# A change to a kernel

A Trainium2 kernel in raw Bass. Each change is traced through the code before it is run; then its result is given, and at the end why.

## The inputs

From the reference program:

~~~python
kernel_name = 'mk_sandwich_d1_jaxref_r8_2fe901'
~~~

The reference program's inputs, by name, type and shape:

~~~text
L0_attn_x: float32 [1, 2048, 128]
L0_attn_Wq: float32 [128, 128]
L0_attn_Wk: float32 [128, 128]
L0_attn_Wv: float32 [128, 128]
L0_attn_gq: float32 [8]
L0_attn_gk: float32 [8]
L0_attn_Wo: float32 [128, 128]
L0_attn_bo: float32 [128]
L0_attn_ln_w: float32 [128]
L0_attn_ln_b: float32 [128]
L0_ffn_ln_gamma: float32 [128]
L0_ffn_ln_beta: float32 [128]
L0_ffn_router_w: float32 [128, 8]
L0_ffn_gate_up_w: float32 [8, 128, 1024]
L0_ffn_down_w: float32 [8, 512, 128]
L0_ffn_shared_gate_up_w: float32 [128, 256]
L0_ffn_shared_down_w: float32 [128, 128]
~~~

## The kernel

This version passes the check below. Parts that the changes do not touch are left out, as marked.

~~~python
from contextlib import ExitStack
import concourse.bass as bass
from concourse import mybir
P = 128
T = 2048
D = 128
H = 16
HD = D // H
SLOTS = 4
G = 4
NG = H // G
TB = 512
SUB = TB // P
NB = T // TB
ST = T // P
E = 8
F = 512
FC = F // P
NQKV = 3 * D + H
NT = 15
NU = NT + 1
WE = 2 * F + FC * D
GS, DS = 3, 5
ROUNDS = NG * ST
LAG = 3
# ... lines 26 to 34 left out
ALU = mybir.AluOpType
ACT = mybir.ActivationFunctionType
AX_X = mybir.AxisListType.X
LOW_SLOT, HIGH_AGAIN, LOW_AGAIN = (1, 2), (2, 1), (3, 3)
C_ID, C_MA, C_MB, C_IO = 0, P, 2 * P, 3 * P
C_FULL, C_UPTO, C_TILE = C_IO + E, C_IO + E + SUB, C_IO + E + SUB + E * E
V_LNW, V_LNB, V_GAM, V_BET, V_GQ, V_GK, V_BO = 0, 1, 2, 3, 4, 5, 5 + HD
V_GROW, V_BROW = V_BO + D, V_BO + 2 * D
NCONST, NVEC = C_TILE + NT, 5 + HD + 3 * D
K_IDENT, K_UNDER, K_ONES = 0, P, 2 * P
# ... lines 45 to 54 stand in the diff
MAX_ROUND, BOUND_ROUND, SCALE_ROUND, SPLIT_ROUND = 17, 26, 29, 33
PROLOGUE = [("tokens", 0), ("project", 0), ("square", 0), ("tokens", 1), ("project", 1), ("high", 0),
            ("square", 1), ("turn", 0), ("tokens", 2), ("rounds", 1), ("high", 1), ("project", 2),
            ("square", 2), ("turn", 1), ("tokens", 3), ("rounds", 1), ("high", 2), ("project", 3), ("rounds", 1),
            ("square", 3), ("turn", 2), ("rounds", 2), ("high", 3), ("rounds", 3), ("turn", 3)]
WIDE_FROM = 9
def score_pair(n):
    return (n - 2 * WIDE_FROM) % 3 if n >= 2 * WIDE_FROM else n % 2
def scores_before(n):
    return max([m + 1 for m in range(max(n - 40, 0), n) if score_pair(m) == score_pair(n)], default=0)
PARTS = [(u, part) for u in range(1, NU) for part in (0, 1, 2)] + [(u, 1) for u in range(NU, NU + LAG)]
CARRIED_PARTS = PARTS[LAST_PART + 1 - FIRST_PART:]
def parts_in(i, k):
    parts = [(i - 1, *CARRIED_PARTS[n])
             for n, at in enumerate(CARRIED) if at == k and i > 1]
    parts += [(i, 0, part) for part, at in SHARED_PARTS.items() if at == k]
# ... lines 71 to 73 left out
def build(nc, x, wqkv, vecs, consts, ident16, wo, router, gu, down, out):
    ctx = ExitStack()
    with ctx:
        def sb(name, shape, dt=F32):
            return ctx.enter_context(nc.sbuf_tensor(name, shape, dt))
        def sem(name):
            return ctx.enter_context(nc.semaphore(name))
# ... lines 81 to 85 left out
        hid_hi = sb("hid_hi", [P, LAG, TB], F16)
        hid_lo = sb("hid_lo", [P, LAG, TB], F16)
        vg = sb("vg", [P, ST, H, HD])
        qT = sb("qT", [P, NG, TB], F16)
        coll = sb("coll", [P, NG, TB])
# ... lines 91 to 102 left out
        gu_ring = sb("gu_ring", [P, GS, 4 * F], F16)
        dn_ring = sb("dn_ring", [P, DS, 2 * FC * D], F16)
# ... lines 105 to 139 left out
        over = sb("over", [P, NT, E])
        tilef = sb("tilef", [P, NT])
        tile_e = sb("tile_e", [P, 2, NT], I32)
# ... lines 143 to 150 left out
        y_out = work[:, 14 * TB:14 * TB + NT * D].rearrange("p (n d) -> p n d", d=D)
        xg = work[:, 18 * TB:18 * TB + NT * D].bitcast(F16).rearrange("p (n d) -> p n d", d=2 * D)
# ... lines 153 to 160 left out
        gu_more = [kT_rows[:, n * 4 * F:(n + 1) * 4 * F] for n in range(4)] + [res_rows[:, n * 4 * F:(n + 1) * 4 * F] for n in (2, 3)]
        dn_more = [vg_rows[:, n * 2 * FC * D:(n + 1) * 2 * FC * D] for n in range(4)]
        NQK = 2 * SUB * H
        with ExitStack() as pro_ctx:
            def scratch(name, shape, dt=F32):
                return pro_ctx.enter_context(nc.sbuf_tensor(name, shape, dt))
# ... lines 167 to 177 left out
        raw = [m.rearrange("p (s n) -> p s n", s=SUB)
               for m in (pwork[:, TB:TB + SUB * NQKV], coll[:].rearrange("p g t -> p (g t)")[:, 0:SUB * NQKV])]
# ... lines 180 to 188 left out
        xs_dram = nc.dram_tensor("xs_dram", (NT * P, 2 * D), F16).ap()
        ys_dram = [nc.dram_tensor(f"ys_dram{n}", (NT * P, D), F32).ap() for n in (0, 1)]
        S = ctx.enter_context(nc.psum_tensor("S", [P, G, TB], F32))
        AV = ctx.enter_context(nc.psum_tensor("AV", [P, TB], F32))
        GB = ctx.enter_context(nc.psum_tensor("GB", [P, TB], F32))
        UO = ctx.enter_context(nc.psum_tensor("UO", [P, 2, TB], F32))
        UB, OB = UO[:, 0, :], UO[:, 1, :]
# ... lines 196 to 214 left out
        weights_saved = [sem(f"weights_saved{n}") for n in range(GS)]
        mask_ready = sem("mask_ready")
        rank_mm = sem("rank_mm")
        slot_ready = sem("slot_ready")
        tile_ready = sem("tile_ready")
        row_ready = sem("row_ready")
        scattered = sem("scattered")
        tiles_in = [sem(f"tiles_in{n}") for n in range(3)]
        tile_mm = sem("tile_mm")
        tile_turned = sem("tile_turned")
        gu_loaded = [sem(f"gu_loaded{n}") for n in range(GS)]
        dn_loaded = [sem(f"dn_loaded{n}") for n in range(DS)]
# ... lines 227 to 233 stand in the diff
        h_ready = sem("h_ready")
        hT_mm = sem("hT_mm")
        hT_ready = sem("hT_ready")
        qkv_mm = sem("qkv_mm")
        raw_ready = sem("raw_ready")
        sq_ready = sem("sq_ready")
        unit_ready = sem("unit_ready")
        hi_ready = sem("hi_ready")
        lo_ready = sem("lo_ready")
        repeated = sem("repeated")
# ... lines 244 to 256 left out
        proj_read = sem("proj_read")
        place_ready = sem("place_ready")
# ... lines 259 to 264 left out
        gate_mm = sem("gate_mm")
        up_mm = sem("up_mm")
        gate_clipped = sem("gate_clipped")
        prod_ready = sem("prod_ready")
        sg_ready = sem("sg_ready")
        hid_ready = sem("hid_ready")
        hid_high = sem("hid_high")
        hid_split = sem("hid_split")
        down_mm = sem("down_mm")
        out_ready = sem("out_ready")
# ... lines 275 to 310 stand in the diff
            return min(u + 2, NT)
        def tile_group(t):
            return 0 if t < 2 else 1 if t < 8 else 2
        def scale(n):
            return scl[:, n:n + 1]
        def score_banks(i, k, half):
            pair = score_pair(2 * (i * ROUNDS + k) + half)
            return UO[:] if pair == 2 else S[:, 2 * pair:2 * pair + 2, :]
        def turned_bank(b, n):
            dst = (q_out if b else qT[:]) if n < 2 else kT[:, :, b * TB:(b + 1) * TB]
            return dst[:, 2 * (n % 2):2 * (n % 2) + 2, :], (UB, OB)[n % 2].bitcast(F16).rearrange("p (g t) -> p g t", g=2)
        def rsqrt(link, v, y, t, halves=(0, 1)):
# ... lines 323 to 346 left out
        def wait(eng, s, value):
            if not isinstance(value, int) or value > 0:
                eng.wait_ge(s, value)
        block = ctx.enter_context(nc.Block())
        @block.sync
        def _(sp):
# ... lines 353 to 361 left out
            sp.dma_start(xs_dram.rearrange("(n p) d -> p n d", p=P),
                         gu_ring[:].rearrange("p n d -> p (n d)")[:, 0:NT * 2 * D].rearrange("p (n d) -> p n d", d=2 * D)).then_inc(xs_cleared, 16)
# ... lines 364 to 369 left out
                sp.dma_start(qT[:, g, :], q_dram[i + 1, :, g, :]).then_inc(q_staged[g], 16)
            def residual(i):
                wait(sp, out_ready, i - 2)
                sp.dma_start(x1[i % 2], x[:, (i - 1) * SUB:i * SUB, :]).then_inc(in_x1, 16)
            def save_weights(e):
                sp.wait_ge(weights_split, e + 1)
                sp.dma_start(gu_dram[e], gu_ring[:, e % GS, :]).then_inc(weights_saved[e % GS], 16)
                sp.dma_start(dn_dram[e], dn_ring[:, e % GS, :]).then_inc(weights_saved[e % GS], 16)
            def load_weights(i, t):
# ... lines 379 to 388 stand in the diff
                t0, t1 = ((0, 2), (2, 8), (8, NT))[n]
                if n == 0:
                    sp.wait_ge(scattered, i * 2 * SUB * 16)
                    wait(sp, tile_mm, (i - 1) * NT)
                sp.dma_start(xg[:, t0:t1, :], xs_dram[t0 * P:t1 * P, :].rearrange("(n p) d -> p n d", p=P)).then_inc(tiles_in[n], 16)
            def save_y(i, t):
# ... lines 395 to 401 stand in the diff
            def experts(i, attention):
# ... lines 403 to 418 stand in the diff
                for t in range(3):
                    load_weights(i, t)
                    if i > 1:
                        save_y(i - 1, NT - 5 + t)
                if i > 1:
                    save_y(i - 1, NT - 2)
                load_tiles(i, 0)
                if i > 1:
                    save_y(i - 1, NT - 1)
                load_tiles(i, 1)
                load_tiles(i, 2)
                for t in range(3, NT):
                    while attention and (staged + 1) * ST < FIRST_PART + 3 * (t - 3) + 2:
                        stage(i, staged)
                        staged += 1
# ... lines 434 to 442 stand in the diff
            stage(0, 0)
            sp.wait_ge(bound_ready, 1)
            sp.dma_start(bound_dram.rearrange("(p n) -> p n", n=3), bound[:]).then_inc(bound_saved, 16)
            sp.wait_ge(bound_saved, 16)
            sp.dma_start(bounds[:], bound_dram.partition_broadcast(P)).then_inc(in_bounds, 16)
            stage(0, 1)
            for e in range(E):
                save_weights(e)
            stage(0, 2)
# ... lines 452 to 454 left out
            for n in range(GS):
                sp.wait_ge(weights_saved[n], len(range(n, E, GS)) * 32)
# ... lines 457 to 460 left out
            save_result(NB - 1)
            save_result(NB)
# ... lines 463 to 466 left out
        def _(pool):
            nc.gpsimd.memset(gu_ring[:].rearrange("p n d -> p (n d)")[:, 0:NT * 2 * D], 0.0).then_inc(cleared, 1)
# ... lines 469 to 474 left out
            def scatter(i, pairs):
                if pairs[0] == 0:
                    pool.wait_ge(slot_ready, i)
                    pool.wait_ge(row_ready, i * 2)
                    if i == 1:
                        pool.wait_ge(xs_cleared, 16)
                    for n in range(3):
                        wait(pool, tiles_in[n], (i - 1) * 16)
                for n in pairs:
                    nc.gpsimd.indirect_dma_start(
                        xs_dram, bass.IndirectOffsetOnAxis(ap=slot[:, i % 2, n:n + 1], axis=0),
# ... lines 486 to 492 stand in the diff
                        wait(pool, out_ready, i - 1)
                for n in pairs:
                    nc.gpsimd.indirect_dma_start(
                        (y_last if late(i) else y_tok)[:, n // SUB, n % SUB, :], None, ys_dram[i % 2],
                        bass.IndirectOffsetOnAxis(ap=slot[:, i % 2, n:n + 1], axis=0)).then_inc(y_gathered[i % 2], 16)
            def product(i, u):
                n = (i - 1) * NU + u
                pool.wait_ge(prod_ready, n + 1)
                pool.wait_ge(sg_ready, n + 1)
# ... lines 502 to 504 left out
            for i in range(1, NB + 1):
                if i == 1:
                    scatter(i, range(8))
                elif late(i):
                    scatter(i, range(8))
                    product(i - 1, NU - 2)
                    product(i - 1, NU - 1)
                else:
                    scatter(i, (0, 1, 2, 3))
                    product(i - 1, NU - 2)
                    scatter(i, (4, 5, 6, 7))
# ... lines 516 to 523 stand in the diff
        @block.scalar
        def _(act):
            for dst, src in ((const_sb, consts), (vec_sb, vecs), (id16, ident16)):
                act.dma_start(dst[:], src).then_inc(in_const, 16)
            act.wait_ge(setup, 1)
            nc.scalar.activation(twt[:, 0, 0, 0:1], sig_bias[:], ACT.Sigmoid).then_inc(act_warm, 1)
            def transposed(b):
                act.wait_ge(hT_mm, b + 1)
                wait(act, qkv_mm, b * SUB)
                nc.scalar.activation(hT, UB, ACT.Copy).then_inc(hT_ready, 1)
            def project(b):
                if b >= 2:
                    act.wait_ge(lo_ready, 2 * b - 2)
                for j in range(SUB):
                    act.wait_ge(qkv_mm, b * SUB + j + 1)
                    nc.scalar.activation(raw[b % 2][:, j, :], (GB, OB)[j % 2][:, 0:NQKV], ACT.Copy).then_inc(raw_ready, 1)
# ... lines 540 to 553 left out
            def silu(i, c):
                n = (i - 1) * NU + c
                act.wait_ge(gate_clipped, n + 1)
                if n >= 2:
                    act.wait_ge(hid_ready, n - 1)
                nc.scalar.activation(sg[c % 2], gate_c[c % 2], ACT.Sigmoid, scale=scale(S_SIG)).then_inc(sg_ready, 1)
            def tile_copied(i, t):
                act.wait_ge(tile_mm, (i - 1) * NT + t + 1)
                act.wait_ge(up_mm, (i - 1) * NU + t - 1 if t >= 3 else (i - 2) * NU + t + NT - 1)
                nc.scalar.activation(xT[:, t % 3, :], tile_bank(i, t), ACT.Copy).then_inc(tile_turned, 1)
            def hidden_high(i, c):
                n = (i - 1) * NU + c
                act.wait_ge(hid_ready, n + 1)
                if n >= LAG:
                    act.wait_ge(down_mm, n - LAG + 1)
                nc.scalar.activation(hid_hi[:, n % LAG], hid[c % 2], ACT.Copy).then_inc(hid_high, 1)
            def top_weights(i):
                act.wait_ge(diff_ready, i)
                nc.scalar.activation(twt[:, i % 2, 0, :], tdiff[:], ACT.Sigmoid, scale=-1.0).then_inc(twt_ready, 1)
                nc.scalar.activation(twt[:, i % 2, 1, :], tdiff[:], ACT.Sigmoid).then_inc(twt_ready, 1)
            def sigmoids(i, k):
                for half in (0, 1):
                    act.wait_ge(score_mm, i * 2 * ROUNDS + 2 * k + half + 1)
                    nc.scalar.activation(
                        res[:, k % 2, 2 * half:2 * half + 2, :].rearrange("p h t -> p (h t)"),
                        score_banks(i, k, half).rearrange("p h t -> p (h t)"), ACT.Sigmoid,
                        bias=-SHARP * THRESH, scale=SHARP / (QK_SCALE * QK_SCALE)).then_inc(sig_done, 1)
            def rounds(i, experts, first=0):
                for k in range(first, ROUNDS):
                    sigmoids(i, k)
                    if experts:
                        if k == ROUTE_ROUND:
                            top_weights(i)
                        for j, u, part in parts_in(i, k):
                            if part == 0:
# ... lines 589 to 603 left out
            for u, part in CARRIED_PARTS:
                if part == 0:
                    silu(NB - 1, u)
            for u in range(NU + 1):
                if u < NU:
                    silu(NB, u)
                if u == 0:
                    hidden_high(NB - 1, NU - 2)
                    hidden_high(NB - 1, NU - 1)
# ... lines 613 to 617 left out
        def _(pe):
            pe.wait_ge(in_qkv, 16)
            pe.wait_ge(in_const, 3 * 16)
            def turn_hidden(b, turned):
                pe.wait_ge(h_ready, b * SUB + SUB)
                wait(pe, qk_copied, 4 * turned)
                wait(pe, hT_ready, b)
                for j in range(SUB):
                    mm = nc.tensor.transpose(UB[:, j * P:(j + 1) * P], tok[:, j, :], ident)
                mm.then_inc(hT_mm, 1)
            def project_qkv(b, turned):
# ... lines 629 to 631 left out
                wait(pe, qk_copied, 4 * turned)
                for j in range(SUB):
                    wait(pe, raw_ready, max(b * SUB + j - 1, 0))
                    bank, h, n = (GB, OB)[j % 2], hT[:, j * P:(j + 1) * P], 2 * D + H
# ... lines 636 to 638 left out
            def turn_qk(b, projected, tokens):
# ... lines 640 to 642 left out
                for n in range(4):
# ... lines 644 to 647 left out
                    bank = (UB, OB)[n % 2][:].bitcast(F16)
                    for gg in (0, 1):
                        for j in range(SUB):
                            first = j * H + (2 * (n % 2) + gg) * G
                            mm = nc.tensor.transpose(
                                bank[:, gg * TB + j * P:gg * TB + (j + 1) * P],
                                split[:, n // 2, first:first + G, :, :].rearrange("p n s d -> p (n s d)"), id16[:, K_IDENT:K_IDENT + P])
                    mm.then_inc(qk_tr, 1)
            def scores(i, k):
# ... lines 657 to 659 left out
                elif s == 0:
                    pe.wait_ge(q_staged[g], i * 16)
                for j in range(G):
                    if j % 2 == 0:
                        wait(pe, sig_done, scores_before(2 * (i * ROUNDS + k) + j // 2))
# ... lines 665 to 671 left out
            def values(i, k):
                g, s = k // ST, k % ST
                if s == 0:
                    wait(pe, coll_ready, i * NG + g)
                if i == 0:
                    pe.wait_ge(vg_ready, s // SUB + 1)
                for j in range(G):
                    if j % 2 == 0:
                        pe.wait_ge(sig_done, i * 2 * ROUNDS + 2 * k + j // 2 + 1)
                    mm = nc.tensor.matmul(AV[32 * j:32 * j + HD, :], vg[:, s, G * g + j, :], res[:, k % 2, j, :],
                                          start=s == 0, stop=s == ST - 1)
                mm.then_inc(av_mm, 1)
            def gate_rows(i, g, readers):
                free(readers)
                if i == 0 and g == 0:
                    pe.wait_ge(setup, 7)
                nc.tensor.matmul(GB[:], gm_a[:], qT[:, g, :], start=True, stop=False)
                nc.tensor.matmul(GB[:], gm_b[:], qT[:, g, :], start=False, stop=True).then_inc(gateb_mm, 1)
            def project_first(i, g, readers):
                if g == 0:
                    free(readers)
# ... lines 693 to 695 left out
                for j in range(SUB):
                    nc.tensor.matmul(GB[:, j * D:(j + 1) * D], coll[:, g, j * P:(j + 1) * P], wo_sb[:, g, :],
                                     start=g == 0 and j == 0, stop=False)
            def project_last(i):
                pe.wait_ge(coll_ready, i * NG)
                for j in range(SUB):
                    mm = nc.tensor.matmul(GB[:, j * D:(j + 1) * D], coll[:, NG - 1, j * P:(j + 1) * P], wo_sb[:, NG - 1, :],
                                          start=False, stop=j == SUB - 1)
                mm.then_inc(proj_mm, 1)
            def turn_tokens(i):
                pe.wait_ge(n2_ready, i)
                for j in range(SUB):
                    mm = nc.tensor.transpose(GB[:, j * P:(j + 1) * P], tok[:, j, :], ident)
                mm.then_inc(n2_mm, 1)
            def route(i):
                pe.wait_ge(xn_ready, i * 3 - 2)
                for j in range(SUB):
                    mm = nc.tensor.matmul(GB[:, j * E:(j + 1) * E], xnT[:, j * P:(j + 1) * P], rws[:], start=True, stop=True)
                mm.then_inc(router_mm, 1)
            def free(readers):
                for s, value in readers:
                    wait(pe, s, value)
            def rank(i, readers):
                free(readers)
                pe.wait_ge(mask_ready, i)
                under, ones = id16[:, K_UNDER:K_UNDER + P], id16[:, K_ONES:K_ONES + P]
                for j in range(SUB):
                    for m in range(j + 1):
                        nc.tensor.matmul(GB[:, j * E:(j + 1) * E], under if m == j else ones, mask[:, m, :], start=m == 0, stop=m == j)
                for m in range(SUB):
                    mm = nc.tensor.matmul(GB[:, SUB * E:(SUB + 1) * E], ones, mask[:, m, :], start=m == 0, stop=m == SUB - 1)
                mm.then_inc(rank_mm, 1)
            def turn_tile(i, t):
                pe.wait_ge(tiles_in[tile_group(t)], i * 16)
                if t >= 2 and late(i):
                    pe.wait_ge(tile_turned, (i - 1) * NT + t - 1)
# ... lines 732 to 734 left out
            def three_passes(bank, w_hi, w_lo, v_hi, v_lo, first=True, last=True):
                for n, (w, v) in enumerate(((w_hi, v_hi), (w_hi, v_lo), (w_lo, v_hi))):
                    mm = nc.tensor.matmul(bank, w, v, start=first and n == 0, stop=last and n == 2)
# ... lines 738 to 748 left out
            def gate(i, u, readers):
                n, m = (i - 1) * NU + u, (i - 1) * NT + u - 1
                free(readers)
                if u == 0:
                    pe.wait_ge(xn_ready, i * 3)
                    pe.wait_ge(weights_split, E + 1)
                else:
                    pe.wait_ge(tile_turned, m + 1)
                    pe.wait_ge(*gu_place(i, u - 1)[1:])
                expand(gate_bank(i, u), u, i, 0).then_inc(gate_mm, 1)
                return [(gate_clipped, n + 1)]
            def up(i, u, readers):
                n, m = (i - 1) * NU + u, (i - 1) * NT + u - 1
                free(readers)
                expand(up_bank(i, u), u, i, 1).then_inc(up_mm, 1)
                return [(prod_ready, n + 1)]
            def shared_out(i, readers):
                n = (i - 1) * NU
                free(readers)
                pe.wait_ge(hid_split, n + 1)
                for j in range(SUB):
                    t = slice(j * P, (j + 1) * P)
                    mm = three_passes(shared_bank(i)[:, j * D:(j + 1) * D], hid_hi[:, n % LAG, t], hid_lo[:, n % LAG, t],
                                      dn_shared[:, 0:D], dn_shared[:, D:2 * D])
                mm.then_inc(down_mm, 1)
                return [(y_ready, n + 1)]
            def hidden_out(i, u, readers):
                n, m = (i - 1) * NU + u, (i - 1) * NT + u - 1
                free(readers)
                pe.wait_ge(hid_split, n + 1)
                pe.wait_ge(*dn_place(i, u - 1)[1:])
                w = dn_place(i, u - 1)[0].rearrange("p (h c d) -> p h c d", h=2, c=FC)
                for c in range(FC):
                    t = slice(c * P, (c + 1) * P)
                    mm = three_passes(y_bank(i, u), hid_hi[:, n % LAG, t], hid_lo[:, n % LAG, t], w[:, 0, c, :], w[:, 1, c, :],
                                      c == 0, c == FC - 1)
                mm.then_inc(down_mm, 1)
                return [(y_ready, n + 1)]
            def turn_tiles(i, u, readers):
                free(readers)
                for t in turned_with(u):
                    turn_tile(i, t)
                return [(tile_turned, (i - 1) * NT + turned_until(u))]
            def unit_part(i, u, part, readers):
                if part == 0:
                    return gate(i, u, readers)
                if part == 2:
                    return up(i, u, readers)
                read = []
                if u > LAG:
                    read += hidden_out(i, u - LAG, readers)
                if turned_with(u):
                    read += turn_tiles(i, u, [] if u > LAG else readers)
                return read
            def rounds(i, experts, first=0):
                readers = [(gateb_copied, i * NG)] if experts else [(qk_copied, 4 * NB)]
                for k in range(first, ROUNDS):
                    parts = parts_in(i, k)
                    scores(i, k)
                    if experts:
                        if k == OUT_ROUND:
                            project_last(i)
                            readers = [(proj_read, i)]
                        if k == TURN_ROUND:
                            free(readers)
                            turn_tokens(i)
                        if k == ROUTE_ROUND:
                            route(i)
                            readers = [(diff_ready, i)]
                        if k == RANK_ROUND:
                            rank(i, readers)
                            readers = [(place_ready, i)]
                    for j, u, part in parts[:1]:
                        readers = unit_part(j, u, part, readers)
                    if PROJECT_ROUND <= k < PROJECT_ROUND + NG - 1:
                        project_first(i, k - PROJECT_ROUND, readers)
                    if k > 0:
                        values(i, k - 1)
                    elif i > 0:
                        values(i - 1, ROUNDS - 1)
                    if (i, LAG, 1) in parts:
                        readers = shared_out(i, readers)
                    for j, u, part in parts[1:]:
                        readers = unit_part(j, u, part, readers)
                    if k in GATE_ROUNDS:
                        g = GATE_ROUNDS.index(k)
                        gate_rows(i, g, readers)
                        readers = [(gateb_copied, i * NG + g + 1)]
            def late_out(i, u):
                n = (i - 1) * NU + u
                if u == 0:
                    shared_out(i, [(prod_ready, n + LAG)])
                else:
                    hidden_out(i, u, [(y_ready, n - 1)])
            done, tokens, projected, turned = 0, 0, 0, 0
            for what, b in PROLOGUE:
# ... lines 845 to 847 left out
                elif what == "project":
                    project_qkv(b, turned)
                    projected += 1
                elif what == "turn":
                    turn_qk(b, projected, tokens)
                    turned += 1
                elif what == "rounds":
                    for k in range(done, done + b):
                        scores(0, k)
                        if k > 0:
                            values(0, k - 1)
                    done += b
            rounds(0, False, done)
            for i in range(1, NB):
# ... lines 862 to 880 stand in the diff
                    late_out(NB, u - LAG)
                turn_tiles(NB, u, [])
                if u > 0:
                    up(NB, u, [(prod_ready, n - 1)] + ([(y_ready, (NB - 1) * NU + 1)] if u == LAG + 1 else []))
            for u in range(NU - LAG, NU):
                late_out(NB, u)
        @block.vector
        def _(dve):
            v = nc.vector
            v.memset(sig_bias[:], -SHARP * THRESH).then_inc(setup, 1)
            v.memset(AV[:], 0.0).then_inc(setup, 1)
            v.memset(pause[:], 0.0).then_inc(out_saved, 16)
            s_var, s_t, s_fac = (small[:, n, :] for n in range(3))
            def stats(link, src, first=0, count=SUB):
# ... lines 895 to 900 left out
                aggregate(link, first, count)
            def aggregate(link, first=0, count=SUB):
                for j in range(count):
                    ins = v.bn_aggr(mv[:, first + j, :], bst[:, j, :])
# ... lines 905 to 922 left out
            def tokens(b):
                wait(dve, hT_mm, b)
# ... lines 925 to 985 left out
            def collapse(i, g):
                dve.wait_ge(av_mm, i * ROUNDS + (g + 1) * ST)
                dve.wait_ge(gateb_copied, i * NG + g + 1)
                if g == 0:
                    wait(dve, proj_mm, i)
                v.tensor_tensor(coll[:, g, :], AV[:], gate_q[:], ALU.mult).then_inc(coll_ready, 1)
            def attention_out(i, link):
                dve.wait_ge(proj_mm, i)
                sums = []
                for j in range(SUB + 1):
                    if j < SUB:
                        link.count(v.tensor_tensor(tok[:, j, :], GB[:, j * D:(j + 1) * D], vec_sb[:, V_BO:V_BO + D], ALU.add))
# ... lines 998 to 1002 left out
                dve.memset(pause[:], 0.0).then_inc(proj_read, 1)
# ... lines 1004 to 1015 left out
                if i > 1:
                    unit_part(i - 1, *CARRIED_PARTS[0])
# ... lines 1018 to 1025 left out
            def expert_in(i):
                dve.wait_ge(n2_mm, i)
                v.tensor_scalar(xnT, GB[:], scale(S_GAM), scale(S_BET), ALU.mult, ALU.add).then_inc(xn_ready, 1)
# ... lines 1029 to 1037 left out
            def rows_split(i):
                wait(dve, scattered, (i - 1) * 2 * SUB * 16)
# ... lines 1040 to 1042 left out
            def choose(i, link):
                dve.wait_ge(router_mm, i)
                link(v.tensor_copy(logit[:], GB[:, 0:SUB * E].rearrange("p (s e) -> p s e", s=SUB)), alone=True)
# ... lines 1046 to 1063 left out
            def places(i, link):
                dve.wait_ge(rank_mm, i)
                k4 = const_sb[:, C_FULL:C_FULL + SUB]
                under = const_sb[:, C_UPTO:C_UPTO + E * E].rearrange("p (a b) -> p a b", a=E)
                link(v.tensor_tensor(full[:], GB[:, SUB * E:(SUB + 1) * E].unsqueeze(2).to_broadcast([P, E, SUB]),
                                     k4.unsqueeze(1).to_broadcast([P, E, SUB]), ALU.is_gt))
                link(v.tensor_reduce(tiles[:], full[:], AX_X, ALU.add))
                link(v.tensor_tensor(upto[:], tiles[:].unsqueeze(1).to_broadcast([P, E, E]), under, ALU.mult))
                link(v.tensor_reduce(ends[:], upto[:], AX_X, ALU.add))
                link(v.tensor_tensor(starts[:], ends[:], tiles[:], ALU.subtract))
                v.scalar_tensor_tensor(out=place[:], in0=starts[:].unsqueeze(1).to_broadcast([P, SUB, E]), scalar=float(P),
                                       in1=GB[:, 0:SUB * E].rearrange("p (s e) -> p s e", s=SUB), op0=ALU.mult, op1=ALU.add).then_inc(place_ready, 1)
                dve.wait_ge(place_ready, i)
                link(v.tensor_tensor(picked[:], hot[:], place[:].unsqueeze(1).to_broadcast([P, 2, SUB, E]), ALU.mult))
                link(v.tensor_reduce(slotf[:], picked[:].rearrange("p n s e -> p (n s) e"), AX_X, ALU.add))
                v.tensor_copy(slot[:, i % 2, :], slotf[:]).then_inc(slot_ready, 1)
                link(v.tensor_tensor(over[:], const_sb[:, C_TILE:C_TILE + NT].unsqueeze(2).to_broadcast([P, NT, E]),
                                     ends[:].unsqueeze(1).to_broadcast([P, NT, E]), ALU.is_ge))
                link(v.tensor_reduce(tilef[:], over[:], AX_X, ALU.add))
                v.tensor_scalar(tile_e[:, i % 2, :], tilef[:], float(E - 1), None, ALU.min).then_inc(tile_ready, 1)
            def hidden(i, u, part):
                n = (i - 1) * NU + u
                if part == 0:
# ... lines 1087 to 1089 left out
                    v.tensor_scalar(gate_c[u % 2], gate_bank(i, u), scale(S_HI), scale(S_LO), ALU.min, ALU.max).then_inc(gate_clipped, 1)
                else:
                    dve.wait_ge(up_mm, n + 1)
                    dve.wait_ge(gate_clipped, n + 1)
                    if n >= 2:
                        dve.wait_ge(hid_ready, n - 1)
                    v.scalar_tensor_tensor(out=prod[u % 2], in0=gate_c[u % 2], scalar=scale(S_PROD), in1=up_bank(i, u),
                                           op0=ALU.mult, op1=ALU.mult).then_inc(prod_ready, 1)
            def hidden_low(i, u):
                n = (i - 1) * NU + u
                if not high_by_act(i, u):
                    dve.wait_ge(hid_ready, n + 1)
                    if n >= LAG:
                        dve.wait_ge(down_mm, n - LAG + 1)
                    v.tensor_copy(hid_hi[:, n % LAG], hid[u % 2]).then_inc(hid_high, 1)
                dve.wait_ge(hid_high, n + 1)
                v.tensor_tensor(hid_lo[:, n % LAG], hid[u % 2], hid_hi[:, n % LAG], ALU.subtract).then_inc(hid_split, 1)
            def tile_copied(i, t):
                dve.wait_ge(tile_mm, (i - 1) * NT + max(t + 1, 2))
                if t >= 3 or i > 1:
                    dve.wait_ge(up_mm, (i - 1) * NU + t - 1 if t >= 3 else (i - 2) * NU + t + NT - 1)
                v.tensor_copy(xT[:, t % 3, :], tile_bank(i, t)).then_inc(tile_turned, 1)
            def outputs(i, u):
                dve.wait_ge(down_mm, (i - 1) * NU + u + 1)
# ... lines 1114 to 1122 stand in the diff
                outputs(i, NU - LAG + n)
            def unit_part(i, u, part):
                if part == 0:
                    hidden(i, u, 0)
                elif part == 1:
                    if not late(i):
                        for t in turned_with(u):
                            tile_copied(i, t)
                        if u > LAG:
                            outputs(i, u - LAG)
                    if late(i) and u < LAG:
                        outputs(i - 1, NU - LAG + u)
                    elif late(i):
                        outputs(i, u - LAG)
                    if late(i) and u < 2:
                        hidden_low(i - 1, NU - 2 + u)
                    elif 2 <= u < NU + 2:
                        hidden_low(i, u - 2)
                    if u == LAG and not late(i):
                        outputs(i, u - LAG)
                else:
                    hidden(i, u, 2)
# ... lines 1145 to 1154 left out
            def scale_all():
# ... lines 1156 to 1171 left out
                link(v.tensor_tensor(col_of(S_OUT), col_of(S_SIG), power[:, 2:3], ALU.mult))
                link(v.tensor_scalar(col_of(S_OUT), col_of(S_OUT), 2.0 ** (HID_BITS - X_TOP), None, ALU.mult))
# ... lines 1174 to 1177 left out
            def split_weights(e):
                if e < E:
                    gu_to, dn_to = gu_ring[:, e % GS, :], dn_ring[:, e % GS, :]
                    if e == 0:
                        dve.wait_ge(xs_cleared, 16)
                    if e >= GS:
                        dve.wait_ge(weights_saved[e % GS], e // GS * 32)
# ... lines 1185 to 1187 left out
                for s, to, src in ((S_W, gu_to, gu_in(e)), (S_D, dn_to, down_in(e))):
                    w = to.shape[1] // 2
                    link.count(v.tensor_scalar(to[:, 0:w], src, scale(s), None, ALU.mult))
                    hi.append(link.n)
                for n, (s, to, src) in enumerate(((S_W, gu_to, gu_in(e)), (S_D, dn_to, down_in(e)))):
                    w = to.shape[1] // 2
                    link.after(hi[n])
                    ins = v.scalar_tensor_tensor(out=to[:, w:2 * w], in0=src, scalar=scale(s), in1=to[:, 0:w],
# ... lines 1196 to 1200 left out
            def finish(i, link, step):
                y = y_last if late(i) else y_tok
# ... lines 1203 to 1223 left out
            def gates(i, g):
                dve.wait_ge(gateb_mm, i * NG + g + 1)
                wait(dve, coll_ready, i * NG + g)
                v.tensor_scalar(gate_q[:], GB[:], 1.0 / QK_SCALE, None, ALU.mult).then_inc(gateb_copied, 1)
            def rounds(i, experts):
                for k in range(ROUNDS):
                    if experts:
                        if k == OUT_ROUND:
                            attention_out(i, link)
                        if k == TURN_ROUND:
                            expert_in(i)
                        if k == ROUTE_ROUND:
# ... lines 1236 to 1243 stand in the diff
                        if k == SPLIT_SHARED_ROUND:
                            shared_in(i)
                    else:
                        if MAX_ROUND <= k < MAX_ROUND + E + 1:
                            weight_max(k - MAX_ROUND)
                        if k == BOUND_ROUND:
                            bound_all()
                        if k == SCALE_ROUND:
                            scale_all()
                        if k >= SPLIT_ROUND and (k - SPLIT_ROUND) % 2 == 0 and k < SPLIT_ROUND + 2 * (E + 1):
# ... lines 1254 to 1256 left out
                    elif k == 0 and i > 0:
                        collapse(i - 1, NG - 1)
                    if k in GATE_ROUNDS:
                        gates(i, GATE_ROUNDS.index(k))
                    if i > 1 and k in FINISH_ROUNDS:
                        finish(i - 1, link, FINISH_ROUNDS.index(k))
            rounds(0, False)
            for i in range(1, NB):
                rounds(i, True)
            collapse(NB - 1, NG - 1)
            attention_out(NB, link)
# ... lines 1268 to 1275 stand in the diff
                    shared_in(NB)
            for u in range(NU):
                for part in (0, 2, 1) if u == 0 else (0, 1, 2):
                    unit_part(NB, u, part)
            for n in range(LAG):
                drain(NB, n)
            for i in (NB - 1, NB):
                for step in range(7):
                    finish(i, link, step)
def _layout(inputs):
# ... lines 1286 to 1290 left out
    first = (rows[:, None] % 32) < 16
    consts = np.concatenate([np.eye(P), same_head & first, same_head & ~first,
                             np.broadcast_to(np.arange(E), (P, E)), np.broadcast_to(P * np.arange(SUB), (P, SUB)),
                             np.broadcast_to(np.tri(E).reshape(1, -1), (P, E * E)),
                             np.broadcast_to(np.arange(NT), (P, NT))], axis=1).astype(f)
# ... lines 1296 to 1329 left out
~~~

## The check

Each version is built for the chip and then run in the instruction-level simulator with its race detector on. The run must end, and the outputs must be finite and agree with the reference within bounds. A version can fail by a data race, a semaphore race, a deadlock, NaN or inf, wrong values, a read of memory that it has not written, or a refusal by the build. The simulator fills memory that was never written with NaN and refuses most reads of bytes that still belong to an earlier tile. The race detector takes semaphore waits and drains, with what follows from them, as order. Queue order serves between TensorE's matmuls and transposes, except in the row-tile case below; on another engine it does not order a compute instruction's write after an earlier compute instruction's read, whatever the distance. It also counts as data races, when nothing orders them, two engines on one PSUM bank and 32-partition quadrant, reads included; two matmuls from different row tiles of one tiling mode into one bank and quadrant; and two Pool instructions in which different Q7 cores both read or both write the same 16 partitions, the cores being counted from each operand's start partition. A wait on an engine's compute instruction covers its earlier compute instructions. Most reads of SBUF or PSUM bytes last written under another tensor's name are refused, padding included.

## Change 1, to the kernel above

~~~diff
--- before.py
+++ after.py
@@ -45,10 +45,10 @@
 S_X, S_W, S_D, S_HI, S_LO, S_SIG, S_PROD, S_OUT, S_GAM, S_BET, S_RX = range(11)
 X_TOP, HID_BITS = 14, 22
 OUT_ROUND, TURN_ROUND, ROUTE_ROUND, RANK_ROUND = 1, 8, 9, 11
-FINISH_ROUNDS = (37, 38, 40, 41, 43, 44, 46)
+FINISH_ROUNDS = (38, 41, 44, 50, 53, 56, 59)
 FIRST_PART, LAST_PART = 23, 60
-CARRIED = (5, 12, 13, 14, 15, 16, 17, 18, 19, 20)
-SPLIT_SHARED_ROUND = 13
+CARRIED = (5, 13, 14, 15, 16, 17, 18, 19, 20, 20)
+SPLIT_SHARED_ROUND = 14
 SHARED_PARTS = {0: 21, 1: 21, 2: 22}
 PROJECT_ROUND = LAST_PART + 1
 GATE_ROUNDS = (ST - 1, 2 * ST - 1, 3 * ST - 1, LAST_PART)
@@ -227,7 +227,7 @@
         gu_extra = [sem(f"gu_extra{n}") for n in range(len(gu_more))]
         dn_extra = [sem(f"dn_extra{n}") for n in range(len(dn_more))]
         y_ready = sem("y_ready")
-        y_saved = sem("y_saved")
+        y_saved = [sem(f"y_saved{n}") for n in (0, 1)]
         y_gathered = [sem(f"y_gathered{n}") for n in (0, 1)]
         setup = sem("setup")
         pro = sem("pro")
@@ -275,36 +275,39 @@
         out_saved = sem("out_saved")
         def late(i):
             return i == NB
+        def in_tail(i, u):
+            return late(i) or i == NB - 1 and u >= NU - 2
         def gate_bank(i, u):
-            return S[:, 0, :] if late(i) and u % 2 else GB[:]
+            return S[:, 0, :] if in_tail(i, u) and u % 2 else GB[:]
         def up_bank(i, u):
-            return (S[:, 1, :] if u % 2 else UB) if late(i) else GB[:]
+            return (S[:, 1, :] if u % 2 else UB) if in_tail(i, u) or (i, u) == (NB - 1, NU - 3) else GB[:]
         def shared_bank(i):
             return UB if late(i) else GB[:]
         def y_bank(i, u):
-            return ((OB if u % 2 else AV[:]) if late(i) or (i == NB - 1 and u >= NU - LAG) else GB[:])[:, 0:D]
+            return ((OB if u % 2 else AV[:]) if late(i) or i == NB - 1 and u >= NU - 5 else GB[:])[:, 0:D]
         def tile_bank(i, t):
             return S[:, 2 + t % 2, :].bitcast(F16)[:, 0:2 * P] if late(i) else GB[:].bitcast(F16)[:, (2 + t % 2) * 2 * P:(3 + t % 2) * 2 * P]
         def high_by_act(i, u):
             return late(i) or i == NB - 1 and u >= NU - 2
-        def place_of(i, t, ring, loaded, more, extra, first):
-            if late(i) and first <= t < first + len(more):
-                return more[t - first], extra[t - first], 16
-            m = (i - 1) * NT + (t - len(more) if late(i) and t >= first else t)
-            return ring[:, m % len(loaded), :], loaded[m % len(loaded)], (m // len(loaded) + 1) * 16
-        def reader_of(i, t, depth, more, first):
-            if late(i) and first <= t < first + len(more):
+        def y_rows(i):
+            return (coll[:].rearrange("p g t -> p (g t)")[:, 0:NT * D].rearrange("p (n d) -> p n d", d=D) if late(i) else y_out)
+        def place_of(i, t, ring, loaded, more, extra):
+            m, depth = (i - 1) * NT + t, len(loaded)
+            if late(i):
+                use, n = divmod(t, len(more) + depth)
+                if n < len(more):
+                    return more[n], extra[n], (use + 1) * 16
+                m = (i - 1) * NT + n - len(more)
+            return ring[:, m % depth, :], loaded[m % depth], (m // depth + 1) * 16
+        def reader_of(i, t, depth, more):
+            if late(i) and t < len(more):
                 return 0
-            v = (t - len(more) if late(i) and t >= first else t) - depth
-            if v < 0:
-                i, v = i - 1, v + NT
-            elif late(i) and v >= first:
-                v += len(more)
-            return (i - 1) * NU + v + 2 if i > 0 else 0
+            m = (i - 1) * NT + t - depth - (len(more) if late(i) else 0)
+            return m // NT * NU + m % NT + 2 if m >= 0 else 0
         def gu_place(i, t):
-            return place_of(i, t, gu_ring, gu_loaded, gu_more, gu_extra, 1)
+            return place_of(i, t, gu_ring, gu_loaded, gu_more, gu_extra)
         def dn_place(i, t):
-            return place_of(i, t, dn_ring, dn_loaded, dn_more, dn_extra, 0)
+            return place_of(i, t, dn_ring, dn_loaded, dn_more, dn_extra)
         def turned_with(u):
             return (0, 1) if u == 0 else tuple(range(u + 1, min(u + 2, NT)))
         def turned_until(u):
@@ -379,10 +382,10 @@
                 e = sp.value_load(tile_e[0:1, i % 2, t:t + 1], min_val=0, max_val=E - 1)
                 if late(i) and t == 0:
                     sp.wait_ge(av_mm, NB * ROUNDS)
-                wait(sp, up_mm, reader_of(i, t, GS, gu_more, 1))
+                wait(sp, up_mm, reader_of(i, t, GS, gu_more))
                 to, loaded, _ = gu_place(i, t)
                 sp.dma_start(to, gu_dram[bass.ds(e, 1)].rearrange("o p n -> p (o n)")).then_inc(loaded, 16)
-                wait(sp, down_mm, reader_of(i, t, DS, dn_more, 0))
+                wait(sp, down_mm, reader_of(i, t, DS, dn_more))
                 to, loaded, _ = dn_place(i, t)
                 sp.dma_start(to, dn_dram[bass.ds(e, 1)].rearrange("o p n -> p (o n)")).then_inc(loaded, 16)
             def load_tiles(i, n):
@@ -395,7 +398,7 @@
                 if t == 0:
                     wait(sp, y_gathered[i % 2], (i - 1) // 2 * 2 * SUB * 16)
                 sp.wait_ge(y_ready, (i - 1) * NU + t + 2)
-                sp.dma_start(ys_dram[i % 2][t * P:(t + 1) * P, :], y_out[:, t, :]).then_inc(y_saved, 16)
+                sp.dma_start(ys_dram[i % 2][t * P:(t + 1) * P, :], y_rows(i)[:, t, :]).then_inc(y_saved[i % 2], 16)
             def save_result(i):
                 sp.wait_ge(out_ready, i)
                 sp.dma_start(out[:, (i - 1) * SUB:i * SUB, :], result).then_inc(out_saved, 16)
@@ -403,16 +406,17 @@
                 staged = 0
                 sp.wait_ge(tile_ready, i)
                 if late(i):
-                    for t in range(5):
+                    for t in range(3):
                         load_weights(i, t)
                     for n in range(3):
                         load_tiles(i, n)
                     for t in range(5):
+                        load_weights(i, 3 + t)
                         save_y(i - 1, NT - 5 + t)
-                        load_weights(i, 5 + t)
-                    for t in range(10, NT):
+                    for t in range(8, NT):
                         load_weights(i, t)
-                        save_y(i, t - 10)
+                        if t >= 10:
+                            save_y(i, t - 10)
                     for t in range(5, NT):
                         save_y(i, t)
                     return
@@ -434,9 +438,9 @@
                     load_weights(i, t)
                     if t >= 6:
                         save_y(i, t - 6)
-                    if t == 11 and 1 < i < NB:
-                        save_result(i - 1)
                 save_y(i, NT - 6)
+                if i > 1:
+                    save_result(i - 1)
                 for g in range(staged, NG if attention else 0):
                     stage(i, g)
             sp.wait_ge(q_saved, 16 * NB)
@@ -486,7 +490,7 @@
                         xrow[:, n % SUB, :], None).then_inc(scattered, 16)
             def gather(i, pairs):
                 if pairs[0] == 0:
-                    pool.wait_ge(y_saved, i * NT * 16)
+                    pool.wait_ge(y_saved[i % 2], (i + 1) // 2 * NT * 16)
                     if i == 1:
                         pool.wait_ge(q_saved, NB * 16)
                     if not late(i):
@@ -516,8 +520,8 @@
                     product(i - 1, NU - 1)
                 for u in range(NU if late(i) else NU - 2):
                     product(i, u)
-                    if late(i) and 1 <= u <= 2 * SUB:
-                        gather(i - 1, (u - 1,))
+                    if late(i) and 7 <= u < 7 + 2 * SUB:
+                        gather(i - 1, (u - 7,))
                     elif 1 < i < NB and 1 <= u <= SUB:
                         gather(i - 1, (2 * u - 2, 2 * u - 1))
             gather(NB, range(8))
@@ -862,19 +866,21 @@
                 rounds(i, True)
             values(NB - 1, ROUNDS - 1)
             project_last(NB)
-            readers = unit_part(NB - 1, *CARRIED_PARTS[0], [(proj_read, NB)])
-            free(readers)
+            unit_part(NB - 1, *CARRIED_PARTS[0], [])
+            pe.wait_ge(proj_read, NB)
             turn_tokens(NB)
             route(NB)
             rank(NB, [(diff_ready, NB)])
-            readers = [(place_ready, NB)]
-            for u, part in CARRIED_PARTS[1:-LAG]:
-                readers = unit_part(NB - 1, u, part, readers)
+            for u in (NU - 2, NU - 1):
+                n = (NB - 2) * NU + u
+                gate(NB - 1, u, [(place_ready, NB)] if u % 2 == 0 else [])
+                hidden_out(NB - 1, u - LAG, [])
+                up(NB - 1, u, [(prod_ready, n - 1)])
             for u in range(NU):
                 n = (NB - 1) * NU + u
-                gate(NB, u, readers if u == 0 else [(gate_clipped, n - 1)] if u >= 2 else [])
+                gate(NB, u, [(gate_clipped, n - 1)])
                 if u == 0:
-                    up(NB, u, [])
+                    up(NB, u, [(prod_ready, n - 1)])
                 if u < LAG:
                     late_out(NB - 1, NU - LAG + u)
                 else:
@@ -1114,9 +1120,9 @@
                 if u == 0:
                     v.tensor_scalar(acc[i % 2], shared_bank(i).rearrange("p (s d) -> p s d", s=SUB), scale(S_OUT), None, ALU.mult).then_inc(y_ready, 1)
                     return
-                if u == 1:
-                    wait(dve, y_saved, (i - 1) * NT * 16)
-                v.tensor_scalar(y_out[:, u - 1, :], y_bank(i, u), scale(S_OUT), None, ALU.mult).then_inc(y_ready, 1)
+                if u == 1 and not late(i):
+                    wait(dve, y_saved[(i - 1) % 2], i // 2 * NT * 16)
+                v.tensor_scalar(y_rows(i)[:, u - 1, :], y_bank(i, u), scale(S_OUT), None, ALU.mult).then_inc(y_ready, 1)
             def drain(i, n):
                 if n < 2:
                     hidden_low(i, NU - 2 + n)
@@ -1236,8 +1242,8 @@
                             choose(i, link)
                             rows_scaled(i, link)
                         if k == RANK_ROUND:
+                            places(i, link)
                             rows_split(i)
-                            places(i, link)
                         for j, u, part in parts_in(i, k):
                             if k != CARRIED[0]:
                                 unit_part(j, u, part)
@@ -1268,8 +1274,8 @@
             expert_in(NB)
             choose(NB, link)
             rows_scaled(NB, link)
+            places(NB, link)
             rows_split(NB)
-            places(NB, link)
             for u, part in CARRIED_PARTS[1:-LAG]:
                 unit_part(NB - 1, u, part)
                 if u == NU - 2 and part == 0:
~~~

### Trace

1. Hunks in order.
   - Constants: `FINISH_ROUNDS`, `CARRIED` and `SPLIT_SHARED_ROUND` move.
   - `y_saved` becomes two semaphores by parity.
   - `in_tail` is new. Gate, up and y banks change for block NB-1's last units. `y_rows` puts block NB's y in `coll`. `place_of` and `reader_of` now rotate over spare slots plus ring.
   - SP: reader arguments, the late load/save order and the place of `save_result` change.
   - Pool: the `y_saved` count changes and late gathers run at u = 7..14.
   - PE tail: the carried units are written out with new banks and waits.
   - DVE: `outputs` waits and destination change; `places` goes before `rows_split`.

2. Carried schedule. `PARTS` has 48 entries and `PARTS[38:]` is (13,2),(14,0),(14,1),(14,2),(15,0),(15,1),(15,2),(16,1),(17,1),(18,1). They land on rounds 5,13,14,15,16,17,18,19,20,20. Can two parts in round 20 block each other? PE issues hidden_out(14), then `values(i, 19)`, then hidden_out(15) with reader y_ready of 14. DVE does outputs(14), hidden_low(15), outputs(15). values(19) waits only on ACT's sigmoids of round 19. No cycle appears. Round 13 follows rank at 11, and `readers` is `place_ready`.

3. Finish rounds 38..59. gather(i-1) runs after product(i,1..4), whose parts lie near rounds 23 to 34, so finish waits on nothing later than itself. SP reaches `save_result(i - 1)` after `save_y(i, NT - 6)`, which needs unit 10's output at round 60; `out_ready` came at 59. Group 3's stage follows and is needed only at round 48 of the next block. `residual(i)` waits for `out_ready` i-2, already reached. What memory `result` occupies is left out.

4. `y_saved`. Counts are 15*16 = 240 per block.
   - gather: i=1 waits [1]≥240, i=2 [0]≥240, i=3 [1]≥480, i=4 [0]≥480.
   - outputs: i=1 waits 0, i=2 [1]≥240, i=3 [0]≥240.

   Could block 3's saves meet gather(1)'s wait early? `wait(sp, y_gathered[i % 2], ...)` at t == 0 asks 128 for i=3, so gather(1) is past it. Block 4 is guarded likewise against gather(2). Each wait asks for a full total, which agrees with the Trainium skill's DMA page on shared completion semaphores.

5. `coll` as y rows: 15*128 = 1920 of 2048 floats, same tensor name. Its last PE read is `project_last(NB)`; DVE's attention_out(NB) waits `proj_mm` NB before any outputs(NB,·) write. Save DMAs wait `y_ready`. `y_last` is not shown; even if it lay there, gather(NB) waits for all saves.

6. Late weight slots. gu has 6 spares + 3 ring.
   - t=0..5: spares, reader 0, after `av_mm`.
   - t=6: ring m=45, slot 0, value 256. The reader is m=42, 2*16+12+2=46, index 45, which is unit 13 holding tile 12: the slot's old tenant.
   - t=9: spare 0, value 32, reader 50, index 49 = (4,1), tile 0.
   - t=14: spare 5, reader tile 5.

   dn has 4+5: t=4 takes m=45, slot 0, and its reader 44 is index 43 = (3,11), tile 10 = m 40, slot 0. t=8 waits 48; t=9 waits 50; t=14 waits 55 = (4,6). A spare's second increment follows the consumer that waited for 16, so the waits are not ambiguous.

7. SP order for deadlock. Loads 0..2, tiles, then loads 3..7 mixed with saves (3,10..14). save(3,14) needs outputs(3,15), at DVE's late u=2; PE there needs gates of tiles 0 and 1, loaded already. load(8) needs up_mm 48 and down_mm 48, both met by then. load(14) needs PE's u=9, which uses tile 8. save(4,0) needs gather(2) and outputs(4,1). Pool's gather(3) comes after product(4,7), while block 3's saves need no product beyond that. No cycle.

8. PE tail: up(3,13) with `[]` goes to UB. Does a score bank remain unread there? Pair 2's last half is n=509; `values(NB - 1, ROUNDS - 1)` waits for sig_done 512. GB is then guarded by `pe.wait_ge(proj_read, NB)` before turn_tokens.

9. up(3,14) also takes UB, yet waits prod_ready n-1 = 45, which covers only unit 12. Does the unit-13 read race? gate(3,14) on the same PE queue waits `place_ready` NB. DVE runs `unit_part(i - 1, *CARRIED_PARTS[0])` inside attention_out(NB), before places(NB), so that later DVE completion covers the read. The weak-looking count is sufficient.

10. Remaining banks.
    - gate(3,14) GB after place_ready; gate(3,15) S0 after all sigmoids.
    - hidden_out(3,11) OB; (3,12) AV, after `coll_ready` NB*NG; (3,13) OB waits y_ready 44, index 43 = unit 11; (3,14) AV waits 45 = unit 12; (3,15) waits 46 = unit 13.
    - gate(4,0) waits gate_clipped 47 = (3,14); gate(4,1) waits 48 = (3,15).
    - up(4,0) waits prod 47 = (3,14) on UB; up(4,1) waits 48 = (3,15) on S1.
    - shared_out(4) waits 51 = (4,2), and up(4,4) waits y_ready 49.
    - hidden_out(4,1) waits 48, unit (3,15) on OB.

    Every reuse of a bank has its reader waited for. Rounds of block 3 stop at hidden_out(10), so AV is not taken during attention.

11. DVE/ACT order in the tail. DVE does clip 14, outputs 11, low 12, prod 14, clip 15, outputs 12, low 13, prod 15. PE issues gate14, out11, up14, gate15, out12, up15, in matching order. hidden_low(13) needs product(3,13), which Pool does in block 3's loop. ACT's hidden_high(3,14) waits down_mm 44 = (3,11). No block.

12. `places` before `rows_split`: slot[i%2] was read by gather(i-2), waited for through y_gathered in finish(i-2); scatter(i-2) by rows_split(i-1). SP's tile_e loads of i-2 precede its saves, which gather awaited. rows_split's inner lines are left out, but it now only runs later. Late gathers u=7..14 cover pairs 0..7, all within NU=16.

13. Weighing: no fault found. The riskiest new access is up(3,14) overwriting UB; it is closed by `gate(NB - 1, u, [(place_ready, NB)] if u % 2 == 0 else [])`. The residual doubt is in the unseen places of `result` and of finish's scratch. The forecast is a pass.

Verdict before the run: it passes the check (chance of passing: 80 in 100).

### Result

The version failed with a data race.

~~~text
RaceCondition: Single-core race (core 0)
READ(dn_ring) without proper synchronization with prior op WRITE(dn_ring) that updates dn_loaded1 to 176, but this READ only waited on dn_loaded1 >= 160. The prior op is SDMA packets on HWDGE queue of SP (qSPDynamicHW) engines 0,1,2,3,4,5,6,7,8,9,10,11,12,13,14,15 (#244 on engine 0).
Prior Instruction I-1529 :  SP DMACopy out=[dt.float16@dn_ring_set+1024:[[5120, 128], [1, 1024]], R64[SP_bcreg0_lo:SP_bcreg0_hi]] in=[dt.float16@dn_dram_set:R[SP_tmp_1527][[1024, 128], [1, 1024]], R64[SP_bcreg0_lo:SP_bcreg0_hi]] queue=qSPDynamicHW mode=Copy oob_is_err=True cce_op=AluOpType.bypass single_packet=False ant_dge_precooked=True  update:S[dn_loaded1]+=16
Current Instruction I-10130 :  PE Matmult wait:S[dn_loaded1]>=160 out=[dt.float32@UO_set+512:[[1024, 128], [1, 128]]] in=[dt.float16@dn_ring_set+1024:[[5120, 128], [1, 128]], dt.float16@hid_hi_set:[[1536, 128], [1, 128]]] start_tensor_calc=True stop_tensor_calc=False tile_size=(128, 128) tile_position=(0, 0) 
~~~

## Trying a fix

The load brings `dn_loaded1` to 176, but the `Matmult` reading slot 1 of `dn_ring` waited only for 160. Its output `UO_set+512` is OB, so the unit is odd: `hidden_out(4, 15)`, tile 14. In `place_of`, `divmod(14, 4 + 5)` gives use 1, n 5. The new line `m = (i - 1) * NT + n - len(more)` drops `use`, giving m = 46 and 160, exactly tile 5's place and count. Tile 5's load already satisfies that. Tile 13 likewise repeats tile 4's count in slot 0. Spares do count `use`, and the gu ring, with 6 + 3 places, is not used twice. A repair can add `use * depth` to m: tiles 13 and 14 become m = 50 and 51, same slots, count 176. Mending `place_of` serves both loader and reader; `reader_of` is right.

~~~diff
--- before.py
+++ after.py
@@ -298,5 +298,5 @@
                 if n < len(more):
                     return more[n], extra[n], (use + 1) * 16
-                m = (i - 1) * NT + n - len(more)
+                m = (i - 1) * NT + use * depth + n - len(more)
             return ring[:, m % depth, :], loaded[m % depth], (m // depth + 1) * 16
         def reader_of(i, t, depth, more):
~~~

Tiles 13 and 14 now wait for 176, the eleventh full load of slots 0 and 1, which their own loads supply. Those loads follow `down_mm` 54 and 55, the consumers of tiles 4 and 5, so the earlier waits for 160 stay safe. Slots and gu counts do not change, and SP already issues both loads without needing units 14 or 15, so no deadlock is added. The remaining risk is a second fault in left-out lines, hidden until now because the run stopped near its end. Chance of passing: 86 in 100.

The patched version passed the check.

The pass confirms that the down weights' targets were the fault and that block NB now runs to its end with right values; no chip ran the patched version. The patch cures the fault: only tiles 13 and 14 get new places in the count, with their slots and reader waits unchanged. It undoes no part of the change and gives up only reads that came too early. The change's other hunks passed together, not each alone.

## Why change 1 failed

The deciding rule is in the Trainium skill's DMA page: a DMA's data has landed once its own full increment is in. A target that an earlier fill of the slot already met orders nothing after the later fill. In the starting kernel `m` rose with every ring fill, so each fill had its own target. With the repeated target a chip could multiply with the earlier tile's weights or half-written ones (not run).

The trace in hindsight. Step 6 went wrong. For the down ring it worked out mainly the readers that a refill waits for, ending at "t=14 waits 55 = (4,6)", which is right but guards the write. It never formed the value that the consumer waits for. For spares it wrote "A spare's second increment follows the consumer that waited for 16"; that the ring's second use also gets a higher target was assumed.

Putting t = 5 and t = 14 into `dn_place`, and comparing the two results, would have shown it. The gate/up ring hid the slip: its t = 9..14 land only on spares, so its ring slots are filled once in block NB. The down ring reaches its slots again at t = 13 and 14.

Step 13's "no fault found" fell with step 6. The other counts in step 6 hold.

Steps 8, 9 and 13 also rest on a wrong bank, without harm to the run. 13 is odd, so `up_bank` gives up(3,13) `S[:, 1, :]` and not UB, and up(3,14) on UB overwrites no product input of unit 13. The wait for sig_done 512 covers that S bank as well, and its next writer, up(3,15), waits prod_ready 46, which covers unit 13.

To carry over. When a change makes a rotation over spare and ring slots wrap within one block, compute for each second fill both the value that its writer waits for and the semaphore target that its consumer waits for, and check that the target rises with every fill of that slot.
